# A change to a kernel

A Trainium2 kernel in raw Bass. Each change is traced through the code before it is run; then its result is given, and at the end why.

## The inputs

From the reference program:

~~~python
kernel_name = 'mk_vit_tower_d1_tok_img768_r4_b7b4ca'
~~~

The reference program's inputs, by name, type and shape:

~~~text
x: float32 [16, 3, 96, 96]
L0_tok_W: float32 [192, 768]
L0_tok_b: float32 [192]
L0_attn_w_in: float32 [192, 768]
L0_attn_b_in: float32 [768]
L0_attn_w_filt: float32 [64, 192]
L0_attn_b_filt: float32 [192]
L0_attn_w_short: float32 [192, 1, 3]
L0_attn_b_short: float32 [192]
L0_attn_w_out: float32 [192, 192]
L0_attn_b_out: float32 [192]
L0_ffn_router_w: float32 [192, 8]
L0_ffn_router_b: float32 [8]
L0_ffn_w1: float32 [8, 192, 288]
L0_ffn_b1: float32 [8, 288]
L0_ffn_w2: float32 [8, 288, 192]
L0_ffn_b2: float32 [8, 192]
~~~

## The kernel

This version passes the check below. Parts that the changes do not touch are left out, as marked.

~~~python
import math
import concourse.bass as bass
from concourse import mybir
from contextlib import ExitStack
D = 192
DA, DB = 128, 64
IMAGES, SEQ = 16, 36
TOK = IMAGES * SEQ
TT = [(s, min(128, TOK - s)) for s in range(0, TOK, 128)]
NT = len(TT)
PIX = 768
KP = PIX // 128
PAIRS = IMAGES // 2
PTOK = 2 * SEQ
POINTS = 54
PF = 2 * POINTS
HALF = TOK // 2
HIM = IMAGES // 2
TAPS = 64
E = 8
HID = 288
HC = E * HID // 128
UNITS = HC // 2
REST = 6
EXPERT = [u - (u > REST) for u in range(UNITS)]
GATE_COL = [(192, 128), (320, 128), (448, 128), (576, 128), (704, 64)]
P_BZA, P_BZB, P_BV1A, P_BV2A, P_BV2B, P_WSA, P_WSB, P_BSA, P_BSB, P_B1 = 0, 1, 2, 3, 4, 5, 8, 11, 12, 13
NPAR = P_B1 + HC
CHUNKS = [(0, 1), (2, 3, 4)]
EPS = 1e-5
W2_STEPS = {1: 3, 5: 4, 9: 5}
LOW_STEPS = {1: 0, 2: 1, 14: 4, 16: 5}
LN2_STEPS = {4: 2, 5: 3, 6: 4}
NORM_LAG = 4
ROUTE_STEP = 16
GATE_STEPS = {8: 0, 25: 1}
MERGE_STEP = 4
PIECES = 6
W1P = HC * 128 // PIECES
W2P = HC // PIECES
WARM = 8
ROOTED = 3
FIRST = (0, 3, KP)
GE_RING, RING = 5, 6
TR2_BANK = (4, 2, 4, 5, 4)
MERGE_BANK = (2, 3, 2, 3, 4)
TR2_LAG = 7
HIGH_LAG, DOWN_LAG, TAKE_LAG = 2, 5, 4
# ... lines 49 to 52 left out
def columns(pack):
    at, found = 0, {}
    for name, width in pack.items():
        found[name] = slice(at, at + width)
        at += width
    return found
def build(nc, xt, tokw, win, binx, rows128, rows65, rows108, late128, b2, w1, w2, c_sel, out):
    f32, f32r, u32 = mybir.dt.float32, mybir.dt.float32r, mybir.dt.uint32
    ALU, ACT, AX = mybir.AluOpType, mybir.ActivationFunctionType, mybir.AxisListType
    ctx = ExitStack()
    with ctx:
        def sb(name, shape, dt=f32):
            return ctx.enter_context(nc.sbuf_tensor(name, shape, dt))
        def sem(name):
            return ctx.enter_context(nc.semaphore(name))
# ... lines 68 to 77 left out
        at = columns(ROWS128)
        ident_s, par_s, iota_s, rb_s = (pk128[:, at[n]] for n in ("ident", "par", "iota", "rb"))
        rw_s = pk128[:, at["rw"]].rearrange("p (a e) -> p a e", a=2)
        at = columns(ROWS65)
        waug_s = pk65[:, at["waug"]]
        basis_s = pk65[:, at["basis"]].rearrange("p (a r) -> p a r", a=2)
        at = columns(ROWS108)
        fwd_s = pk108[:PTOK + 1, at["fwd"]]
        inv_s = pk108[:, at["inv"]].rearrange("p (a t) -> p a t", a=2)
        at = columns(LATE128)
        woa_s, wob_s = pkl[:, at["wo_a"]], pkl[:, at["wo_b"]]
        rw_hl = sb("rw_hl", [128, 2, 2, E], f32r)
        stage = sb("stage", [128, PIECES, 2 * W1P])
        w1_h = sb("w1_h", [128, 2, HC * 128], f32r)
        w1_l = sb("w1_l", [128, HC * 128], f32r)
        stage2 = sb("stage2", [128, PIECES, W2P * D])
        w2_hl = sb("w2_hl", [128, HC, 2, D], f32r)
        b2_s = sb("b2_s", [2 * E, D])
        b2_hl = sb("b2_hl", [128, 2, D], f32r)
        sel_r = sb("sel_r", [128, 2 * 128], f32r)
        eps_s = sb("eps_s", [128, 1])
        scrap = sb("scrap", [128, 4])
        minus_half = sb("minus_half", [128, 1])
        euler = sb("euler", [128, E * len(CHUNKS[-1])])
        idle = sb("idle", [128, 512], mybir.dt.bfloat16)
        h_s = sb("h_s", [128, NT, D])
        h2_s = sb("h2_s", [128, NT, D])
        st = [sb(f"st{n}", [128, NT, 6]) for n in range(2)]
        mv = [sb(f"mv{n}", [128, NT, 2]) for n in range(2)]
        sd = [sb(f"sd{n}", [128, NT]) for n in range(2)]
        rs = [sb(f"rs{n}", [128, NT]) for n in range(2)]
# ... lines 109 to 126 left out
        outer_s = sb("outer_s", [128, 4 * HALF])
        outer = [[[both[:(DA, DB)[k], (2 * k + tap) * HALF:(2 * k + tap + 1) * HALF] for tap in range(2)] for k in range(2)]
                 for both in (tokw_flat, outer_s[:, :])]
        lg = sb("lg", [128, NT, E])
        mx = sb("mx", [128, NT, E])
        ix = sb("ix", [128, NT, E], u32)
        ixf = sb("ixf", [128, NT, 2])
        dl = sb("dl", [128, NT, E])
        ex = sb("ex", [128, NT, E])
        m1 = sb("m1", [128, NT, E])
        m2 = sb("m2", [128, NT, E])
        mk = sb("mk", [128, NT, E])
        em = sb("em", [128, NT, E])
        se = sb("se", [128, NT])
        re = sb("re", [128, NT])
        gt = sb("gt", [128, NT, E])
        ghl = sb("ghl", [128, NT, 2 * E])
        gT = sb("gT", [128, NT * 128], f32r)
        CW = max(sum(TT[t][1] for t in ts) for ts in CHUNKS)
        ge = x_s[:, :GE_RING * CW].rearrange("p (r c) -> p r c", c=CW)
        gm = x_s[:, GE_RING * CW:(GE_RING + 2) * CW].rearrange("p (r c) -> p r c", c=CW)
        gmhl = sb("gmhl", [128, RING, 2 * CW], f32r)
        bank = [ctx.enter_context(nc.psum_tensor(f"bank{i}", [128, 512], f32)) for i in range(8)]
        ld_win, ld_128, ld_65, ld_108, ld_late, ld_b2, ld_binx, ld_sel, stored = map(
            sem, ["ld_win", "ld_128", "ld_65", "ld_108", "ld_late", "ld_b2", "ld_binx", "ld_sel", "stored"])
        ld_w1, ld_w2 = ([sem(f"ld_{n}_{q}") for q in range(PIECES)] for n in ("w1", "w2"))
        ld_x0, ld_tokw = ([sem(f"ld_{n}_{k}") for k in range(len(FIRST) - 1)] for n in ("x0", "tokw"))
        ld_x = [sem(f"ld_x{t}") for t in range(NT)]
        tok_done, spec_mm, tr_done, px_done, fwd_done, gate_mm, wo_done = map(
            sem, ["tok_done", "spec_mm", "tr_done", "px_done", "fwd_done", "gate_mm", "wo_done"])
        tr2_done, rt_done, gtr_done, up_done, gb_done, down_done, unit_done = map(
            sem, ["tr2_done", "rt_done", "gtr_done", "up_done", "gb_done", "down_done", "unit_done"])
        w1_first, win_hi, w1_hi, w2_hi, sm_hi, win_lo, sm_lo = map(
            sem, ["w1_first", "win_hi", "w1_hi", "w2_hi", "sm_hi", "win_lo", "sm_lo"])
        w1_lo, w2_lo = ([sem(f"{n}_lo_{q}") for q in range(PIECES)] for n in ("w1", "w2"))
        idle_set, powers_set, no_gates_set = sem("idle_set"), sem("powers_set"), sem("no_gates_set")
        b2_blank, sel_blank = sem("b2_blank"), sem("sel_blank")
        eps_set, lg_set, spec_ev, h_ready, h2_ready, ones_set = map(
            sem, ["eps_set", "lg_set", "spec_ev", "h_ready", "h2_ready", "ones_set"])
        xt_ready, nb_ready = sem("xt_ready"), sem("nb_ready")
        eps_added = [sem(f"eps_added{k}") for k in (1, 2)]
        stat, var_ready, sd_ready, rs_ready, xn_ready, hi_ready, split = (
            [sem(f"{n}{k}") for k in (1, 2)] for n in
            ("stat", "var_ready", "sd_ready", "rs_ready", "xn_ready", "hi_ready", "split"))
        px_ev, spec_mul, silu_done, gate_done, xs_mid, xs_step, yt_done = map(
            sem, ["px_ev", "spec_mul", "silu_done", "gate_done", "xs_mid", "xs_step", "yt_done"])
        inv_done, y_done = ([sem(f"{n}_{k}") for k in "ab"] for n in ("inv_done", "y_done"))
        lg_ev = [sem("lg_ev_0"), sem("lg_ev_1")]
        taken, half_taken = sem("taken"), sem("half_taken")
        mx_ready, dl_ready, ix_ready, best, exp_done, sum_ready, ghl_ready, gT_ready = map(
            sem, ["mx_ready", "dl_ready", "ix_ready", "best", "exp_done", "sum_ready", "ghl_ready", "gT_ready"])
        gelu_done, gm_done, gmh_done, gml_done = map(
            sem, ["gelu_done", "gm_done", "gmh_done", "gml_done"])
        steps = [(c, j) for c in range(len(CHUNKS)) for j in range(HC)]
        NS = len(steps)
        def rest_of(i):
            c, j = steps[i]
            return 2 * c + j % 2 if j // 2 == REST else None
        def taken_by(u):
            return sum(len(CHUNKS[v // UNITS]) for v in range(u + 1))
        def tile_order(c):
            return CHUNKS[c][-1:] + CHUNKS[c][:-1] if c else CHUNKS[c]
        def unit_bank(u, t):
            if stacks(t):
                return bank[4 + u % 2], 0
            if u == 2 * UNITS - 1 and t == CHUNKS[-1][1]:
                return bank[3], 0
            return bank[u % 2], (t - CHUNKS[u // UNITS][0]) * D
        def stacked(u, t):
            return stacks(t) and u < 2 * UNITS - 1
        def chunk_cols(c):
            s = TT[CHUNKS[c][0]][0]
            return s, sum(TT[t][1] for t in CHUNKS[c])
        def piece1(q):
            return stage[:, q, :].rearrange("p (a n) -> p a n", a=2)
        def piece2(q):
            return stage2[:, q, :].rearrange("p (j d) -> p j d", d=D)
        def transposed(b, rows):
            return bank[b][:, :256].rearrange("p (a c) -> p a c", a=2)[:, :, :rows]
        def stacks(t):
            return 2 * TT[t][1] <= 128
        def high_cols(c, t):
            s, n = TT[t]
            at = s - chunk_cols(c)[0]
            return slice(at, at + n)
        def low_cols(c, t):
            w, last = chunk_cols(c)[1], CHUNKS[c][-1]
            if not stacks(last):
                shift = w
            elif t == last:
                shift = TT[last][1]
            else:
                shift = w + TT[last][1]
            at = high_cols(c, t)
            return slice(at.start + shift, at.stop + shift)
        def tile_of(token):
            return token // 128
        block = ctx.enter_context(nc.Block())
        @block.sync
        def _(sp):
            def load_x(t):
                s, n = TT[t]
                c = slice(KP * s, KP * (s + n))
                sp.dma_start(x_s[:, c], xt[:, c]).then_inc(ld_x[t], 16)
# ... lines 231 to 240 left out
            for q in range(2):
                sp.dma_start(stage[:, q, :], w1[:, q, :]).then_inc(ld_w1[q], 16)
            sp.dma_start(pkl[:, :], late128).then_inc(ld_late, 16)
            sp.dma_start(b2_s[:, :], b2).then_inc(ld_b2, 16)
            for q in range(2, PIECES):
                sp.dma_start(stage[:, q, :], w1[:, q, :]).then_inc(ld_w1[q], 16)
            for q in range(PIECES):
                sp.dma_start(stage2[:, q, :], w2[:, q, :]).then_inc(ld_w2[q], 16)
            for c in range(len(CHUNKS)):
                for k, t in enumerate(tile_order(c)):
                    s, n = TT[t]
                    sp.wait_ge(taken, taken_by((c + 1) * UNITS - 2) + k + 1)
                    sp.dma_start(out[s:s + n, :], h2_s[:n, t, :]).then_inc(stored, 16)
            sp.wait_ge(stored, 16 * NT)
        @block.gpsimd
        def _(pool):
            g = nc.gpsimd
            g.memset(eps_s[:, :], EPS).then_inc(eps_set, 1)
            g.memset(lg[:, :, :], 0.0).then_inc(lg_set, 1)
            g.memset(minus_half[:, :], -0.5)
            g.memset(euler[:, :], math.e).then_inc(powers_set, 1)
            g.memset(b2_hl[:, :, :].bitcast(f32), 0.0).then_inc(b2_blank, 1)
            g.memset(sel_r[:, :].bitcast(f32), 0.0).then_inc(sel_blank, 1)
            g.memset(gT[:, :].bitcast(f32), 0.0).then_inc(no_gates_set, 1)
            def low_w1(q):
                if q == 0:
                    pool.wait_ge(w1_first, 1)
                else:
                    pool.wait_ge(w1_hi, q)
                c = slice(q * W1P, (q + 1) * W1P)
                g.tensor_tensor(w1_l[:, c], piece1(q)[:, 0], w1_h[:, 0, c].bitcast(f32), ALU.subtract).then_inc(w1_lo[q], 1)
                pool.wait_ge(w1_lo[q], 1)
                g.tensor_tensor(w1_h[64:128, 1, c], piece1(q)[64:128, 1], w1_h[64:128, 1, c].bitcast(f32),
                                ALU.subtract).then_inc(w1_lo[q], 1)
                pool.wait_ge(w1_lo[q], 2)
            def low_w2(q):
                pool.wait_ge(w2_hi, q + 1)
                c = slice(q * W2P, (q + 1) * W2P)
                g.tensor_tensor(w2_hl[:, c, 1, :], piece2(q), w2_hl[:, c, 0, :].bitcast(f32), ALU.subtract).then_inc(w2_lo[q], 1)
            def small_lows():
                pool.wait_ge(sm_hi, 2)
                g.tensor_tensor(rw_hl[:, 0, 1, :], rw_s[:, 0], rw_hl[:, 0, 0, :].bitcast(f32), ALU.subtract).then_inc(sm_lo, 1)
                pool.wait_ge(sm_lo, 1)
                g.tensor_tensor(rw_hl[64:128, 1, 0, :], rw_s[64:128, 1], rw_hl[64:128, 1, 0, :].bitcast(f32),
                                ALU.subtract).then_inc(sm_lo, 1)
                pool.wait_ge(sm_lo, 2)
                g.tensor_tensor(b2_hl[:2 * E, 1, :], b2_s[:, :], b2_hl[:2 * E, 0, :].bitcast(f32), ALU.subtract).then_inc(sm_lo, 1)
            def inverse_deviation(n, t):
                rows = TT[t][1]
                pool.wait_ge(eps_added[n], t - ROOTED + 1 if n == 0 else t + 1)
                g.tensor_tensor(rs[n][:rows, t:t + 1], mv[n][:rows, t, 1:2], minus_half[:rows, :], ALU.pow).then_inc(rs_ready[n], 1)
                if n == 1:
                    pool.wait_ge(rs_ready[n], t + 1)
                    g.tensor_scalar(nb[:rows, t:t + 1], mv[n][:rows, t, 0:1], rs[n][:rows, t:t + 1], -1.0, ALU.mult,
                                    ALU.mult).then_inc(nb_ready, 1)
            def exponentials(c):
                ts = CHUNKS[c]
                w = slice(ts[0], ts[-1] + 1)
                pool.wait_ge(dl_ready, c + 1)
                powers_of = euler[:, :len(ts) * E].rearrange("p (t e) -> p t e", e=E)
                g.tensor_tensor(ex[:, w, :], powers_of, dl[:, w, :], ALU.pow).then_inc(exp_done, 1)
            def short(h):
                im = slice(h * HIM, (h + 1) * HIM)
                for tap in range(2):
                    for k, xs in enumerate((xs_a, xs_b)):
                        sv = xs[:, :].rearrange("p (b l) -> p b l", l=SEQ)[:, im, :]
                        ov = outer[h][k][tap].rearrange("p (b l) -> p b l", l=SEQ)
                        if tap == 0:
                            pool.wait_ge(xs_mid, 2 * h + k + 1)
                            dst, src = sv[:, :, 1:], ov[:, :, :-1]
                        else:
                            pool.wait_ge(xs_step, 4 * h + k + 1)
                            dst, src = sv[:, :, :-1], ov[:, :, 1:]
                        g.tensor_tensor(dst, dst, src, ALU.add).then_inc(xs_step, 1)
            pool.wait_ge(sel_blank, 1)
            pool.dma_start(sel_r[:2 * E, :], c_sel).then_inc(ld_sel, 16)
            pool.wait_ge(ld_w1[0], 16)
            g.tensor_copy(w1_h[:, :, :W1P], piece1(0)).then_inc(w1_first, 1)
            pool.wait_ge(powers_set, 1)
            inverse_deviation(0, 3)
            pool.wait_ge(win_lo, 2)
            pool.dma_start(xp_s[PTOK:PTOK + 1, :, :], binx.partition_broadcast(PAIRS).rearrange("(o g) d -> o g d", o=1)).then_inc(ld_binx, 16)
            inverse_deviation(0, 4)
            low_w1(0)
            short(0)
            short(1)
            low_w1(2)
            inverse_deviation(1, 0)
            inverse_deviation(1, 1)
            small_lows()
            low_w1(4)
            low_w1(5)
            exponentials(0)
            low_w2(2)
            low_w2(3)
            inverse_deviation(1, 2)
# ... lines 337 to 340 left out
        def _(act):
# ... lines 342 to 344 left out
            act.dma_start(pk128[:, :], rows128).then_inc(ld_128, 16)
            def cut_high(dst, src, done):
                nc.scalar.activation(dst, src, ACT.Copy).then_inc(done, 1)
            def deviation(t):
                rows = TT[t][1]
                act.wait_ge(var_ready[0], t + 1)
                nc.scalar.activation(sd[0][:rows, t:t + 1], mv[0][:rows, t, 1:2], ACT.Sqrt,
                                     bias=eps_s[:rows, :]).then_inc(sd_ready[0], 1)
            def high_w1(q):
                act.wait_ge(ld_w1[q], 16)
                cut_high(w1_h[:, :, q * W1P:(q + 1) * W1P], piece1(q), w1_hi)
            def high_w2(q):
                act.wait_ge(ld_w2[q], 16)
                cut_high(w2_hl[:, q * W2P:(q + 1) * W2P, 0, :], piece2(q), w2_hi)
            def cut_tile(n, t, done, b):
                s, rows = TT[t]
                act.wait_ge(done, t + 1)
                nc.scalar.activation(xth[:, :, s:s + rows], transposed(b, rows), ACT.Copy).then_inc(hi_ready[n], 1)
            def keep(t, b):
                s, rows = TT[t]
                nc.scalar.activation(xt32[:, :, s:s + rows], transposed(b, rows), ACT.Copy).then_inc(xt_ready, 1)
            tables = [ACT.Sqrt, ACT.Silu, ACT.Gelu]
            def load_table(function):
                nc.scalar.activation(scrap[:, tables.index(function)][:, None], eps_s[:, :], function)
            def filter_spectrum():
                act.wait_ge(spec_mm, 1)
                nc.scalar.activation(spec_s[:, :, :], bank[5][:PF, :2 * D].rearrange("p (a d) -> p a d", a=2),
                                     ACT.Copy).then_inc(spec_ev, 1)
# ... lines 373 to 387 left out
            def taps(h):
                act.wait_ge(xt_ready, (3, NT)[h])
                if h == 0:
                    act.wait_ge(tok_done, NT)
                c = slice(h * HALF, (h + 1) * HALF)
                for k, (xs, x, w, bias, rows) in enumerate(((xs_a, xt32[:, 0], P_WSA, P_BSA, DA),
                                                            (xs_b, xt32[:DB, 1], P_WSB, P_BSB, DB))):
                    nc.scalar.activation(xs[:, c], x[:, c], ACT.Identity, bias=par_s[:rows, bias:bias + 1],
                                         scale=par_s[:rows, w + 1:w + 2])
                    nc.scalar.activation(outer[h][k][0], x[:, c], ACT.Copy, scale=par_s[:rows, w:w + 1])
                    nc.scalar.activation(outer[h][k][1], x[:, c], ACT.Copy, scale=par_s[:rows, w + 2:w + 3]).then_inc(xs_mid, 1)
            def normalise(t):
                rows = TT[t][1]
                act.wait_ge(nb_ready, t + 1)
                nc.scalar.activation(xn[:rows, t, :DA], h2_s[:rows, t, :DA], ACT.Identity, bias=nb[:rows, t:t + 1],
                                     scale=rs[1][:rows, t:t + 1]).then_inc(xn_ready[1], 1)
                nc.scalar.activation(xn[:rows, t, DA:].rearrange("p (a d) -> p a d", a=2),
                                     h2_s[:rows, t:t + 1, DA:].broadcast_to([rows, 2, DB]), ACT.Identity,
                                     bias=nb[:rows, t:t + 1], scale=rs[1][:rows, t:t + 1]).then_inc(xn_ready[1], 1)
            def project(p):
                act.wait_ge(px_done, p + 1)
                nc.scalar.activation(xp_s[:PTOK, 2 * p:2 * p + 2, :], bank[4][:PTOK, :2 * D].rearrange("p (a d) -> p a d", a=2),
                                     ACT.Copy).then_inc(px_ev, 1)
            def silu_a(h):
                act.wait_ge(gate_mm, 5 * h + 1)
                nc.scalar.activation(zs_a[:, h, :], bank[6 + (5 * h) % 2][:, :HALF], ACT.Silu,
                                     bias=par_s[:, P_BZA:P_BZA + 1]).then_inc(silu_done, 1)
            def silu_b(h):
                act.wait_ge(gate_mm, 5 * h + 2)
                nc.scalar.activation(zs_b[64:128, h, :], bank[6 + (5 * h + 1) % 2][0:64, :HALF], ACT.Silu,
                                     bias=par_s[0:64, P_BZB:P_BZB + 1]).then_inc(silu_done, 1)
            filter_spectrum()
# ... lines 420 to 426 left out
            keep(4, 2)
            taps(0)
            high_w1(1)
            project(2)
            silu_a(1)
            taps(1)
            high_w1(2)
            silu_b(1)
            project(3)
            act.wait_ge(ld_b2, 16)
            act.wait_ge(b2_blank, 1)
            cut_high(rw_hl[:, :, 0, :], rw_s, sm_hi)
            cut_high(b2_hl[:2 * E, 0, :], b2_s[:, :], sm_hi)
            load_table(ACT.Gelu)
            high_w1(3)
            normalise(0)
            high_w1(4)
            normalise(1)
            cut_tile(1, 0, tr2_done, TR2_BANK[0])
            cut_tile(1, 1, tr2_done, TR2_BANK[1])
            high_w1(5)
            high_w2(0)
            high_w2(1)
            high_w2(2)
            def gelu(i):
                c, j = steps[i]
                w = chunk_cols(c)[1]
                act.wait_ge(up_done, i + 1)
                if i >= GE_RING:
                    act.wait_ge(gml_done, i - GE_RING + 1)
                nc.scalar.activation(ge[:, i % GE_RING, :w], bank[6 + i % 2][:, :w], ACT.Gelu,
                                     bias=par_s[:, P_B1 + j:P_B1 + j + 1]).then_inc(gelu_done, 1)
            def high(i):
                w = chunk_cols(steps[i][0])[1]
                r = rest_of(i)
                if r is None:
                    act.wait_ge(gelu_done, i + 1)
                    src = ge[:, i % GE_RING, :w]
                else:
                    act.wait_ge(gm_done, r + 1)
                    src = gm[:, r % 2, :w]
                if i >= RING:
                    act.wait_ge(down_done, (i - RING) // 2 + 1)
                nc.scalar.activation(gmhl[:, i % RING, :w], src, ACT.Copy).then_inc(gmh_done, 1)
# ... lines 471 to 483 left out
        def _(dve):
# ... lines 485 to 487 left out
            def stats(n, tiles, src):
                for t in tiles:
                    rows = TT[t][1]
                    dve.wait_ge((h_ready, h2_ready)[n], t + 1)
                    v.bn_stats(st[n][:rows, t, :], src[:rows, t, :]).then_inc(stat[n], 1)
                for t in tiles:
                    rows = TT[t][1]
                    dve.wait_ge(stat[n], t + 1)
                    v.bn_aggr(mv[n][:rows, t, :], st[n][:rows, t, :]).then_inc(var_ready[n], 1)
                    if n == 1 or t >= ROOTED:
                        dve.wait_ge(var_ready[n], t + 1)
                        v.tensor_scalar(mv[n][:rows, t, 1:2], mv[n][:rows, t, 1:2], EPS, None, ALU.add).then_inc(eps_added[n], 1)
            def embed(t):
                rows = TT[t][1]
                dve.wait_ge(tok_done, t + 1)
                v.tensor_tensor(h_s[:rows, t, :], bank[t % 2][:rows, :D], tokb_s[:rows, :], ALU.add).then_inc(h_ready, 1)
                stats(0, (t,), h_s)
            def normalise(t):
                rows = TT[t][1]
                if t < ROOTED:
                    dve.wait_ge(sd_ready[0], t + 1)
                    v.reciprocal(rs[0][:rows, t:t + 1], sd[0][:rows, t:t + 1]).then_inc(rs_ready[0], 1)
                dve.wait_ge(rs_ready[0], t + 1)
                v.tensor_scalar(xn[:rows, t, :DA], h_s[:rows, t, :DA], mv[0][:rows, t, 0:1], rs[0][:rows, t:t + 1],
                                ALU.subtract, ALU.mult).then_inc(xn_ready[0], 1)
                v.tensor_scalar(xn[:rows, t, DA:].rearrange("p (a d) -> p a d", a=2),
                                h_s[:rows, t:t + 1, DA:].broadcast_to([rows, 2, DB]), mv[0][:rows, t, 0:1],
                                rs[0][:rows, t:t + 1], ALU.subtract, ALU.mult).then_inc(xn_ready[0], 1)
            def cut(n, t):
                s, rows = TT[t]
                c = slice(s, s + rows)
                dve.wait_ge(hi_ready[n], t + 1)
                if n == 0:
                    dve.wait_ge(xt_ready, t + 1)
                    src = xt32[:, :, c]
                else:
                    src = transposed(TR2_BANK[t], rows)
                v.tensor_tensor(xtl[:, :, c], src, xth[:, :, c].bitcast(f32), ALU.subtract).then_inc(split[n], 1)
            def low_w2(q):
                dve.wait_ge(w2_hi, q + 1)
                c = slice(q * W2P, (q + 1) * W2P)
                v.tensor_tensor(w2_hl[:, c, 1, :], piece2(q), w2_hl[:, c, 0, :].bitcast(f32), ALU.subtract).then_inc(w2_lo[q], 1)
            def low_w1(q):
                dve.wait_ge(w1_hi, q)
                c = slice(q * W1P, (q + 1) * W1P)
                v.tensor_tensor(w1_l[:, c], piece1(q)[:, 0], w1_h[:, 0, c].bitcast(f32), ALU.subtract).then_inc(w1_lo[q], 1)
                v.tensor_tensor(w1_h[64:128, 1, c], piece1(q)[64:128, 1], w1_h[64:128, 1, c].bitcast(f32),
                                ALU.subtract).then_inc(w1_lo[q], 1)
            def low_win_a():
                dve.wait_ge(win_hi, 1)
                v.tensor_tensor(win_l[:, :], win_s[:, 0, :], win_h[:, 0, :].bitcast(f32), ALU.subtract).then_inc(win_lo, 1)
            def low_win_b():
                dve.wait_ge(win_hi, 2)
                v.tensor_tensor(win_h[64:128, 1, :], win_s[64:128, 1, :], win_h[64:128, 1, :].bitcast(f32),
                                ALU.subtract).then_inc(win_lo, 1)
            def spectrum(p, parts=(0, 1)):
                dve.wait_ge(fwd_done, p + 1)
                dve.wait_ge(spec_ev, 1)
                for k in parts:
                    v.tensor_tensor(p_s[k][:, 2 * p:2 * p + 2, :], bank[5][:PF, :2 * D].rearrange("p (a d) -> p a d", a=2),
                                    spec_s[:, k:k + 1, :].broadcast_to([PF, 2, D]), ALU.mult).then_inc(spec_mul, 1)
            def gate_bank(h, m):
                return bank[6 + (5 * h + m) % 2]
            def first_gate_b(h):
                dve.wait_ge(silu_done, 2 * h + 2)
                v.scalar_tensor_tensor(u_b[:, h, :], gate_bank(h, 1)[64:128, :HALF], par_s[64:128, P_BZB:P_BZB + 1],
                                       zs_b[64:128, h, :], ALU.add, ALU.mult).then_inc(gate_done, 1)
            def first_gate_a(h):
                dve.wait_ge(gate_mm, 5 * h + 3)
                v.scalar_tensor_tensor(u_a[:, h, :], gate_bank(h, 2)[:, :HALF], par_s[:, P_BV1A:P_BV1A + 1],
                                       zs_a[:, h, :], ALU.add, ALU.mult).then_inc(gate_done, 1)
            def second_gate_a(h):
                dve.wait_ge(gate_mm, 5 * h + 4)
                dve.wait_ge(gate_done, 4 * h + 2)
                v.scalar_tensor_tensor(g_a[:, h, :], gate_bank(h, 3)[:, :HALF], par_s[:, P_BV2A:P_BV2A + 1],
                                       u_a[:, h, :], ALU.add, ALU.mult).then_inc(gate_done, 1)
            def second_gate_b(h):
                dve.wait_ge(gate_mm, 5 * h + 5)
                v.scalar_tensor_tensor(g_b[:, h, :], gate_bank(h, 4)[0:DB, :HALF], par_s[0:DB, P_BV2B:P_BV2B + 1],
                                       u_b[:, h, :], ALU.add, ALU.mult).then_inc(gate_done, 1)
            def mix(h, k):
                c = slice(h * HALF, (h + 1) * HALF)
                y, g, r = ((y_a, g_a, DA), (y_b, g_b, DB))[k]
                dve.wait_ge(inv_done[k], h + 1)
                dve.wait_ge(gate_done, 4 * h + 3 + k)
                v.tensor_tensor(y[:r, c], bank[k][:r, :HALF], g[:, h, :], ALU.mult).then_inc(y_done[k], 1)
            def add_short(h, k):
                c = slice(h * HALF, (h + 1) * HALF)
                yt, y, xs, r = ((yt_a, y_a, xs_a, DA), (yt_b, y_b, xs_b, DB))[k]
                dve.wait_ge(y_done[k], h + 1)
                dve.wait_ge(xs_step, 4 * h + 3 + k)
                v.tensor_tensor(yt[:r, c], y[:r, c], xs[:, c], ALU.add).then_inc(yt_done, 1)
            def residual(t):
                rows = TT[t][1]
                dve.wait_ge(wo_done, t + 1)
                v.tensor_tensor(h2_s[:rows, t, :], bank[MERGE_BANK[t]][:rows, :D], h_s[:rows, t, :],
                                ALU.add).then_inc(h2_ready, 1)
            def logits(c):
# ... lines 586 to 602 left out
                dve.wait_ge(mx_ready, ts[-1] + 1)
                v.tensor_tensor(dl[:, w, :], lg[:, w, :], mx[:, w, 0:1].broadcast_to([128, n, E]), ALU.subtract).then_inc(dl_ready, 1)
                for t in ts:
                    last = v.max_index(ix[:, t, :], mx[:, t, :], lg[:, t, :])
                last.then_inc(ix_ready, 1)
                dve.wait_ge(ix_ready, 2 * c + 1)
                v.tensor_copy(ixf[:, w, :], ix[:, w, 0:2]).then_inc(ix_ready, 1)
                dve.wait_ge(ix_ready, 2 * c + 2)
                iota = iota_s[:, None, :].broadcast_to([128, n, E])
                v.tensor_tensor(m1[:, w, :], iota, ixf[:, w, 0:1].broadcast_to([128, n, E]), ALU.is_equal).then_inc(best, 1)
                v.tensor_tensor(m2[:, w, :], iota, ixf[:, w, 1:2].broadcast_to([128, n, E]), ALU.is_equal).then_inc(best, 1)
                dve.wait_ge(best, 4 * c + 2)
                v.tensor_tensor(mk[:, w, :], m1[:, w, :], m2[:, w, :], ALU.add).then_inc(best, 1)
            def gate_values(c):
                ts = CHUNKS[c]
                n, w = len(ts), slice(ts[0], ts[-1] + 1)
                dve.wait_ge(exp_done, c + 1)
                v.reduce_sum(se[:, w], ex[:, w, :], axis=AX.X).then_inc(sum_ready, 1)
                dve.wait_ge(best, 4 * c + 3)
                v.tensor_tensor(em[:, w, :], ex[:, w, :], mk[:, w, :], ALU.mult).then_inc(best, 1)
                dve.wait_ge(sum_ready, 2 * c + 1)
                v.reciprocal(re[:, w], se[:, w]).then_inc(sum_ready, 1)
                dve.wait_ge(best, 4 * c + 4)
                dve.wait_ge(sum_ready, 2 * c + 2)
                v.tensor_tensor(gt[:, w, :], em[:, w, :], re[:, w, None].broadcast_to([128, n, E]), ALU.mult).then_inc(ghl_ready, 1)
                dve.wait_ge(ghl_ready, 3 * c + 1)
                v.tensor_copy(ghl[:, w, 0:E].bitcast(f32r), gt[:, w, :]).then_inc(ghl_ready, 1)
                dve.wait_ge(ghl_ready, 3 * c + 2)
                v.tensor_tensor(ghl[:, w, E:2 * E], gt[:, w, :], ghl[:, w, 0:E], ALU.subtract).then_inc(ghl_ready, 1)
            def gates_down(c):
                s, cols = chunk_cols(c)
                dve.wait_ge(no_gates_set, 1)
                dve.wait_ge(gtr_done, c + 1)
                v.tensor_copy(gT[:2 * E, s:s + cols], bank[3][:2 * E, :cols]).then_inc(gT_ready, 1)
            def weigh(i):
                r, w = rest_of(i), chunk_cols(steps[i][0])[1]
                dve.wait_ge(gelu_done, i + 1)
                dve.wait_ge(gb_done, r + 1)
                v.tensor_tensor(gm[:, r % 2, :w], bank[2 + r % 2][:, :w], ge[:, i % GE_RING, :w], ALU.mult).then_inc(gm_done, 1)
            def low(i):
                c = steps[i][0]
                ts = CHUNKS[c]
                dve.wait_ge(gmh_done, i + 1)
                r = rest_of(i)
                whole = ge[:, i % GE_RING] if r is None else gm[:, r % 2]
                for run in ((ts[:-1], ts[-1:]) if stacks(ts[-1]) else (ts,)):
                    src = slice(high_cols(c, run[0]).start, high_cols(c, run[-1]).stop)
                    dst = slice(low_cols(c, run[0]).start, low_cols(c, run[-1]).stop)
                    last = v.tensor_tensor(gmhl[:, i % RING, dst], whole[:, src],
                                           gmhl[:, i % RING, src].bitcast(f32), ALU.subtract)
                last.then_inc(gml_done, 1)
            def take_tile(u, t, part):
                n = TT[t][1]
                b, at = unit_bank(u, t)
                src, acc = b[part * n:(part + 1) * n, at:at + D], h2_s[:n, t, :]
                if u % UNITS == REST:
                    return v.tensor_tensor(acc, src, acc, ALU.add)
                e = EXPERT[u % UNITS]
                return v.scalar_tensor_tensor(acc, src, gt[:n, t, e:e + 1], acc, ALU.mult, ALU.add)
            def take(u):
                c = u // UNITS
                order = tile_order(c)
                dve.wait_ge(ghl_ready, 3 * c + 1)
                if u % UNITS:
                    dve.wait_ge(taken, taken_by(u - 1))
# ... lines 668 to 753 left out
        def _(pe):
            mm = nc.tensor.matmul
            def five(dst, rows, cols, n, w_h, w_l, x_side, start=True, stop=True):
                terms = ((xth[:, 0], w_h[:, 0]), (xth[:, 0], w_l), (xtl[:, 0], w_h[:, 0]),
                         (xth[:, 1], w_h[:, 1]), (xtl[:, 1], w_h[:, 1]))
                for k, (x, w) in enumerate(terms):
                    a, b = x[:, rows], w[:, cols]
                    if x_side == "moving":
                        a, b = b, a
                    last = mm(dst, a, b, start=start and k == 0, stop=stop and k == len(terms) - 1)
                return last
# ... lines 765 to 767 left out
            def filter_spectrum():
                pe.wait_ge(ld_65, 16)
                for k in range(2):
                    last = mm(bank[5][:PF, k * D:(k + 1) * D], basis_s[:, k, :], waug_s, start=True, stop=True)
                last.then_inc(spec_mm, 1)
            def embed(t):
                s, n = TT[t]
# ... lines 775 to 778 left out
                for k in range(KP):
# ... lines 780 to 782 left out
                    last = mm(bank[t % 2][:n, :D], x_s[:, KP * s + k * n:KP * s + (k + 1) * n], tokw_s[:, k, :],
                              start=k == 0, stop=k == KP - 1)
                last.then_inc(tok_done, 1)
            def transpose(n, t, b, done):
                rows = TT[t][1]
                pe.wait_ge(xn_ready[n], 2 * t + 2)
                if n == 0 and t >= 2:
                    pe.wait_ge(xt_ready, t - 1)
                if n == 1 and t == 0:
                    pe.wait_ge(px_ev, 4)
                if n == 1 and t == 1:
                    pe.wait_ge(h2_ready, 2)
                if n == 1 and t == 3:
                    pe.wait_ge(dl_ready, 1)
                if n == 1 and t >= 2:
                    pe.wait_ge(split[1], t - 1)
                dst = transposed(b, rows)
                nc.tensor.transpose(dst[:, 0], xn[:rows, t, 0:DA], ident_s[:rows, :rows])
                nc.tensor.transpose(dst[:, 1], xn[:rows, t, DA:], ident_s[:rows, :rows]).then_inc(done, 1)
            def project(p):
                pe.wait_ge(split[0], tile_of((2 * p + 2) * PTOK - 1) + 1)
                if p == 0:
                    pe.wait_ge(win_lo, 2)
                else:
                    pe.wait_ge(px_ev, p)
                for q in range(2):
                    g = 2 * p + q
                    last = five(bank[4][:PTOK, q * D:(q + 1) * D], slice(g * PTOK, (g + 1) * PTOK), slice(0, D), 0,
                                win_h, win_l, "stationary")
                last.then_inc(px_done, 1)
            def forward(p):
                pe.wait_ge(px_ev, p + 1)
                if p == 0:
                    pe.wait_ge(ld_binx, 16)
                    pe.wait_ge(ld_108, 16)
                    pe.wait_ge(spec_ev, 1)
                else:
                    pe.wait_ge(spec_mul, 2 * p)
                mm(bank[5][:PF, :2 * D], fwd_s, xp_s[:, 2 * p:2 * p + 2, :], start=True, stop=True).then_inc(fwd_done, 1)
            def gate(h, m):
                i = 5 * h + m
# ... lines 824 to 834 left out
                five(bank[6 + i % 2][:w, :HALF], slice(h * HALF, (h + 1) * HALF), slice(c0, c0 + w), 0,
                     win_h, win_l, "moving").then_inc(gate_mm, 1)
            def inverse(h, k, pairs=range(PAIRS // 2)):
                pe.wait_ge(spec_mul, 4 * (h + 1))
                if h == 0:
# ... lines 840 to 847 left out
                if g == PAIRS // 2 - 1:
                    last.then_inc(inv_done[k], 1)
            def merge(t):
                s, n = TT[t]
# ... lines 852 to 860 left out
                b = bank[MERGE_BANK[t]][:n, :D]
                mm(b, yt_a[:, s:s + n], woa_s, start=True, stop=False)
                mm(b, yt_b[:, s:s + n], wob_s, start=False, stop=True).then_inc(wo_done, 1)
            def logits(c):
                if c == 0:
                    pe.wait_ge(sm_lo, 3)
                    pe.wait_ge(spec_mul, 8)
                pe.wait_ge(split[1], CHUNKS[c][-1] + 1)
                for t in CHUNKS[c]:
                    s, n = TT[t]
                    dst = bank[5][:n, 2 * t * E:2 * (t + 1) * E]
                    mm(dst, xth[:, 0, s:s + n], rw_hl[:, 0, :, :], start=True, stop=False)
                    mm(dst[:, :E], xtl[:, 0, s:s + n], rw_hl[:, 0, 0, :], start=False, stop=False)
                    mm(dst[:, :E], xth[:, 1, s:s + n], rw_hl[:, 1, 0, :], start=False, stop=False)
                    last = mm(dst[:, :E], xtl[:, 1, s:s + n], rw_hl[:, 1, 0, :], start=False, stop=True)
                last.then_inc(rt_done, 1)
            def gates_across(c):
                pe.wait_ge(ghl_ready, 3 * c + 3)
                if c == 0:
                    pe.wait_ge(h2_ready, NT)
                else:
                    pe.wait_ge(gm_done, 2)
                s0 = chunk_cols(c)[0]
                for t in CHUNKS[c]:
                    s, n = TT[t]
                    last = nc.tensor.transpose(bank[3][:2 * E, s - s0:s - s0 + n], ghl[:n, t, :], ident_s[:n, :n])
                last.then_inc(gtr_done, 1)
            def up(i):
                c, j = steps[i]
                s, w = chunk_cols(c)
                if i == 0:
                    pe.wait_ge(gate_done, 8)
                if i >= 2:
                    pe.wait_ge(gelu_done, i - 1)
                if c == 0 and j % 3 == 0:
                    pe.wait_ge(w1_lo[j // 3], 2)
                five(bank[6 + i % 2][:, :w], slice(s, s + w), slice(j * 128, (j + 1) * 128), 1, w1_h, w1_l,
                     "moving").then_inc(up_done, 1)
            def spread(i):
                r, c = rest_of(i), steps[i][0]
                s, w = chunk_cols(c)
                if r == 0:
                    pe.wait_ge(ld_sel, 16)
                if r == 2:
                    pe.wait_ge(gm_done, 1)
                pe.wait_ge(gT_ready, c + 1)
                q = r % 2
                mm(bank[2 + q][:, :w], sel_r[:, q * 128:(q + 1) * 128], gT[:, s:s + w], start=True,
                   stop=True).then_inc(gb_done, 1)
            def down(u):
                c, k = u // UNITS, u % UNITS
# ... lines 912 to 916 left out
                if u < 2:
                    pe.wait_ge(y_done[u], 2)
                else:
                    pe.wait_ge(taken, taken_by(u - 2))
                if u == UNITS:
                    pe.wait_ge(dl_ready, 2)
                if k == REST:
                    pe.wait_ge(gT_ready, c + 1)
                    pe.wait_ge(no_gates_set, 1)
                for t in tile_order(c):
                    s, n = TT[t]
                    b, at = unit_bank(u, t)
                    acc, both = b[:n, at:at + D], b[:, at:at + D]
                    opens = True
                    if k == REST and stacked(u, t):
                        mm(both, gT[:, s:s + 2 * n], b2_hl[:, 0, :], start=True, stop=False)
                        mm(acc, gT[:, s:s + n], b2_hl[:, 1, :], start=False, stop=False)
                        opens = False
                    elif k == REST:
                        mm(acc, gT[:, s:s + n], b2_hl[:, 0, :], start=True, stop=False)
                        mm(acc, gT[:, s:s + n], b2_hl[:, 1, :], start=False, stop=False)
                        opens = False
                    for i in (2 * u, 2 * u + 1):
                        r, j, ends = i % RING, steps[i][1], i % 2 == 1
                        high, low = (gmhl[:, r, cols(c, t)] for cols in (high_cols, low_cols))
                        if not stacked(u, t):
                            mm(acc, high, w2_hl[:, j, 0, :], start=opens, stop=False)
                            mm(acc, high, w2_hl[:, j, 1, :], start=False, stop=False)
                            last = mm(acc, low, w2_hl[:, j, 0, :], start=False, stop=ends)
                        else:
                            stack = gmhl[:, r, high_cols(c, t).start:low_cols(c, t).stop]
                            if not ends:
                                mm(both, stack, w2_hl[:, j, 0, :], start=opens, stop=False)
                            mm(acc, high, w2_hl[:, j, 1, :], start=False, stop=False)
                            if ends:
                                last = mm(both, stack, w2_hl[:, j, 0, :], start=False, stop=True)
                        opens = False
                    if t != tile_order(c)[-1]:
                        last.then_inc(unit_done, 1)
                last.then_inc(down_done, 1)
            embed(0)
            embed(1)
# ... lines 959 to 1014 left out
def hidden_order():
    import numpy as np
    units = np.arange(E * HID).reshape(E, HID)
    whole = HID // 128 * 128
    return np.concatenate([units[:REST, :whole].reshape(-1), units[:, whole:].reshape(-1), units[REST:, :whole].reshape(-1)])
def constants():
# ... lines 1021 to 1038 left out
        rows, cols = slice(b * SEQ, (b + 1) * SEQ), slice(b * POINTS, (b + 1) * POINTS)
# ... lines 1040 to 1045 left out
    sel = np.tile((np.arange(E)[:, None] == expert[None, :]), (2, 1))
    made = dict(basis=basis.reshape(TAPS + 1, -1), fwd=fwd, inv=inv.reshape(PF, -1), ident=np.eye(128),
                iota=np.tile(np.arange(E), (128, 1)), sel=sel)
    return {n: np.ascontiguousarray(a, dtype=np.float32) for n, a in made.items()}
def kernel(x, L0_tok_W, L0_tok_b, L0_attn_w_in, L0_attn_b_in, L0_attn_w_filt, L0_attn_b_filt,
# ... lines 1051 to 1055 left out
    def split_rows(w, twice):
        return w[:DA], np.concatenate([w[DA:], w[DA:]]) if twice else w[DA:]
# ... lines 1058 to 1075 left out
    par[:, P_B1:] = a["L0_ffn_b1"].reshape(-1)[hidden].reshape(HC, 128).T
    wo_a, wo_b = split_rows(a["L0_attn_w_out"], False)
    wo_b = np.concatenate([wo_b, a["L0_attn_b_out"][None]])
    rw_a, rw_b = split_rows(a["L0_ffn_router_w"], True)
    w1 = np.stack(split_rows(a["L0_ffn_w1"].transpose(1, 0, 2).reshape(D, HC * 128)[:, hidden], True), 1)
    w1 = w1.reshape(128, 2, PIECES, W1P).transpose(0, 2, 1, 3).reshape(128, PIECES, 2 * W1P)
    const = constants()
    def pack(rows, layout, **parts):
        assert {n: p.shape[1] for n, p in parts.items()} == layout, (rows, layout)
        return np.concatenate([np.pad(p, ((0, rows - len(p)), (0, 0))) for p in parts.values()], 1)
    def all_rows(row):
        return np.tile(row, (128, 1))
    arrays = dict(
        xt=xt, tokw=np.concatenate([a["L0_tok_W"].T.reshape(KP, 128, D).transpose(1, 0, 2), all_rows(a["L0_tok_b"])[:, None]], 1), win=np.stack([win_a, win_b], 1), binx=b_in[:D],
        rows128=pack(128, ROWS128, ident=const["ident"], par=par, iota=const["iota"],
                     rb=all_rows(a["L0_ffn_router_b"]), rw=np.concatenate([rw_a, rw_b], 1)),
        rows65=pack(TAPS + 1, ROWS65, waug=np.concatenate([a["L0_attn_w_filt"], a["L0_attn_b_filt"][None]]),
                    basis=const["basis"]),
        rows108=pack(PF, ROWS108, fwd=const["fwd"], inv=const["inv"]),
        late128=pack(128, LATE128, wo_a=wo_a, wo_b=wo_b),
        b2=np.concatenate([a["L0_ffn_b2"]] * 2), w1=w1,
        w2=a["L0_ffn_w2"].reshape(HC * 128, D)[hidden].reshape(HC, 128, D).transpose(1, 0, 2).reshape(128, PIECES, W2P * D),
        c_sel=const["sel"])
    arrays = {k: np.ascontiguousarray(v) for k, v in arrays.items()}
    nc = bacc.Bacc("TRN2", target_bir_lowering=False, num_devices=1)
    args = [nc.dram_tensor(k, v.shape, mybir.dt.from_np(v.dtype), kind="ExternalInput").ap() for k, v in arrays.items()]
    out = nc.dram_tensor("out", (TOK, D), mybir.dt.float32, kind="ExternalOutput").ap()
    build(nc, *args, out)
    r = run_bass_kernel_spmd(nc, [arrays], core_ids=[0])
    return r.results[0]["out"].reshape(IMAGES, SEQ, D)
~~~

## The check

Each version is built for the chip and then run in the instruction-level simulator with its race detector on. The run must end, and the outputs must be finite and agree with the reference within bounds. A version can fail by a data race, a semaphore race, a deadlock, NaN or inf, wrong values, a read of memory that it has not written, or a refusal by the build. The simulator fills memory that was never written with NaN and refuses most reads of bytes that still belong to an earlier tile. The race detector takes semaphore waits and drains, with what follows from them, as order. Queue order serves between TensorE's matmuls and transposes, except in the row-tile case below; on another engine it does not order a compute instruction's write after an earlier compute instruction's read, whatever the distance. It also counts as data races, when nothing orders them, two engines on one PSUM bank and 32-partition quadrant, reads included; two matmuls from different row tiles of one tiling mode into one bank and quadrant; and two Pool instructions in which different Q7 cores both read or both write the same 16 partitions, the cores being counted from each operand's start partition. A wait on an engine's compute instruction covers its earlier compute instructions. Most reads of SBUF or PSUM bytes last written under another tensor's name are refused, padding included.

## Change 1, to the kernel above

~~~diff
--- before.py
+++ after.py
@@ -26,6 +26,8 @@
 GATE_COL = [(192, 128), (320, 128), (448, 128), (576, 128), (704, 64)]
 P_BZA, P_BZB, P_BV1A, P_BV2A, P_BV2B, P_WSA, P_WSB, P_BSA, P_BSB, P_B1 = 0, 1, 2, 3, 4, 5, 8, 11, 12, 13
 NPAR = P_B1 + HC
+GATE_LOW = 32
+GROWS = GATE_LOW + 2 * E
 CHUNKS = [(0, 1), (2, 3, 4)]
 EPS = 1e-5
 W2_STEPS = {1: 3, 5: 4, 9: 5}
@@ -92,8 +94,8 @@
         w1_l = sb("w1_l", [128, HC * 128], f32r)
         stage2 = sb("stage2", [128, PIECES, W2P * D])
         w2_hl = sb("w2_hl", [128, HC, 2, D], f32r)
-        b2_s = sb("b2_s", [2 * E, D])
-        b2_hl = sb("b2_hl", [128, 2, D], f32r)
+        b2_s = sb("b2_s", [GROWS, D])
+        b2_hl = sb("b2_hl", [128, D], f32r)
         sel_r = sb("sel_r", [128, 2 * 128], f32r)
         eps_s = sb("eps_s", [128, 1])
         scrap = sb("scrap", [128, 4])
@@ -140,7 +142,7 @@
         se = sb("se", [128, NT])
         re = sb("re", [128, NT])
         gt = sb("gt", [128, NT, E])
-        ghl = sb("ghl", [128, NT, 2 * E])
+        ghl = sb("ghl", [128, NT, 2 * GATE_LOW])
         gT = sb("gT", [128, NT * 128], f32r)
         CW = max(sum(TT[t][1] for t in ts) for ts in CHUNKS)
         ge = x_s[:, :GE_RING * CW].rearrange("p (r c) -> p r c", c=CW)
@@ -160,7 +162,7 @@
             sem, ["w1_first", "win_hi", "w1_hi", "w2_hi", "sm_hi", "win_lo", "sm_lo"])
         w1_lo, w2_lo = ([sem(f"{n}_lo_{q}") for q in range(PIECES)] for n in ("w1", "w2"))
         idle_set, powers_set, no_gates_set = sem("idle_set"), sem("powers_set"), sem("no_gates_set")
-        b2_blank, sel_blank = sem("b2_blank"), sem("sel_blank")
+        b2_blank, sel_blank, ghl_blank = sem("b2_blank"), sem("sel_blank"), sem("ghl_blank")
         eps_set, lg_set, spec_ev, h_ready, h2_ready, ones_set = map(
             sem, ["eps_set", "lg_set", "spec_ev", "h_ready", "h2_ready", "ones_set"])
         xt_ready, nb_ready = sem("xt_ready"), sem("nb_ready")
@@ -259,9 +261,10 @@
             g.memset(lg[:, :, :], 0.0).then_inc(lg_set, 1)
             g.memset(minus_half[:, :], -0.5)
             g.memset(euler[:, :], math.e).then_inc(powers_set, 1)
-            g.memset(b2_hl[:, :, :].bitcast(f32), 0.0).then_inc(b2_blank, 1)
+            g.memset(b2_hl[:, :].bitcast(f32), 0.0).then_inc(b2_blank, 1)
             g.memset(sel_r[:, :].bitcast(f32), 0.0).then_inc(sel_blank, 1)
             g.memset(gT[:, :].bitcast(f32), 0.0).then_inc(no_gates_set, 1)
+            g.memset(ghl[:, :, :], 0.0).then_inc(ghl_blank, 1)
             def low_w1(q):
                 if q == 0:
                     pool.wait_ge(w1_first, 1)
@@ -284,7 +287,9 @@
                 g.tensor_tensor(rw_hl[64:128, 1, 0, :], rw_s[64:128, 1], rw_hl[64:128, 1, 0, :].bitcast(f32),
                                 ALU.subtract).then_inc(sm_lo, 1)
                 pool.wait_ge(sm_lo, 2)
-                g.tensor_tensor(b2_hl[:2 * E, 1, :], b2_s[:, :], b2_hl[:2 * E, 0, :].bitcast(f32), ALU.subtract).then_inc(sm_lo, 1)
+                g.tensor_tensor(b2_hl[GATE_LOW:GROWS, :], b2_s[GATE_LOW:GROWS, :], b2_hl[GATE_LOW:GROWS, :].bitcast(f32),
+                                ALU.subtract).then_inc(sm_lo, 1)
+                pool.wait_ge(sm_lo, 3)
             def inverse_deviation(n, t):
                 rows = TT[t][1]
                 pool.wait_ge(eps_added[n], t - ROOTED + 1 if n == 0 else t + 1)
@@ -315,12 +320,14 @@
             pool.wait_ge(sel_blank, 1)
             pool.dma_start(sel_r[:2 * E, :], c_sel).then_inc(ld_sel, 16)
             pool.wait_ge(ld_w1[0], 16)
+            pool.wait_ge(xn_ready[0], 6)
             g.tensor_copy(w1_h[:, :, :W1P], piece1(0)).then_inc(w1_first, 1)
             pool.wait_ge(powers_set, 1)
             inverse_deviation(0, 3)
             pool.wait_ge(win_lo, 2)
             pool.dma_start(xp_s[PTOK:PTOK + 1, :, :], binx.partition_broadcast(PAIRS).rearrange("(o g) d -> o g d", o=1)).then_inc(ld_binx, 16)
             inverse_deviation(0, 4)
+            pool.wait_ge(xn_ready[0], 2 * NT)
             low_w1(0)
             short(0)
             short(1)
@@ -436,7 +443,7 @@
             act.wait_ge(ld_b2, 16)
             act.wait_ge(b2_blank, 1)
             cut_high(rw_hl[:, :, 0, :], rw_s, sm_hi)
-            cut_high(b2_hl[:2 * E, 0, :], b2_s[:, :], sm_hi)
+            cut_high(b2_hl[:GROWS, :], b2_s[:, :], sm_hi)
             load_table(ACT.Gelu)
             high_w1(3)
             normalise(0)
@@ -626,14 +633,19 @@
                 dve.wait_ge(sum_ready, 2 * c + 2)
                 v.tensor_tensor(gt[:, w, :], em[:, w, :], re[:, w, None].broadcast_to([128, n, E]), ALU.mult).then_inc(ghl_ready, 1)
                 dve.wait_ge(ghl_ready, 3 * c + 1)
-                v.tensor_copy(ghl[:, w, 0:E].bitcast(f32r), gt[:, w, :]).then_inc(ghl_ready, 1)
+                if c == 0:
+                    dve.wait_ge(ghl_blank, 1)
+                pairs = ghl[:, w, :].rearrange("p t (a r) -> p t a r", a=2)
+                v.tensor_copy(pairs[:, :, :, 0:E].bitcast(f32r),
+                              gt[:, w, None, :].broadcast_to([128, n, 2, E])).then_inc(ghl_ready, 1)
                 dve.wait_ge(ghl_ready, 3 * c + 2)
-                v.tensor_tensor(ghl[:, w, E:2 * E], gt[:, w, :], ghl[:, w, 0:E], ALU.subtract).then_inc(ghl_ready, 1)
+                v.tensor_tensor(pairs[:, :, :, E:2 * E], gt[:, w, None, :].broadcast_to([128, n, 2, E]),
+                                pairs[:, :, :, 0:E], ALU.subtract).then_inc(ghl_ready, 1)
             def gates_down(c):
                 s, cols = chunk_cols(c)
                 dve.wait_ge(no_gates_set, 1)
                 dve.wait_ge(gtr_done, c + 1)
-                v.tensor_copy(gT[:2 * E, s:s + cols], bank[3][:2 * E, :cols]).then_inc(gT_ready, 1)
+                v.tensor_copy(gT[:GROWS, s:s + cols], bank[3][:GROWS, :cols]).then_inc(gT_ready, 1)
             def weigh(i):
                 r, w = rest_of(i), chunk_cols(steps[i][0])[1]
                 dve.wait_ge(gelu_done, i + 1)
@@ -883,7 +895,7 @@
                 s0 = chunk_cols(c)[0]
                 for t in CHUNKS[c]:
                     s, n = TT[t]
-                    last = nc.tensor.transpose(bank[3][:2 * E, s - s0:s - s0 + n], ghl[:n, t, :], ident_s[:n, :n])
+                    last = nc.tensor.transpose(bank[3][:GROWS, s - s0:s - s0 + n], ghl[:n, t, :GROWS], ident_s[:n, :n])
                 last.then_inc(gtr_done, 1)
             def up(i):
                 c, j = steps[i]
@@ -928,13 +940,9 @@
                     b, at = unit_bank(u, t)
                     acc, both = b[:n, at:at + D], b[:, at:at + D]
                     opens = True
-                    if k == REST and stacked(u, t):
-                        mm(both, gT[:, s:s + 2 * n], b2_hl[:, 0, :], start=True, stop=False)
-                        mm(acc, gT[:, s:s + n], b2_hl[:, 1, :], start=False, stop=False)
-                        opens = False
-                    elif k == REST:
-                        mm(acc, gT[:, s:s + n], b2_hl[:, 0, :], start=True, stop=False)
-                        mm(acc, gT[:, s:s + n], b2_hl[:, 1, :], start=False, stop=False)
+                    if k == REST:
+                        width, rows = (2 * n, both) if stacked(u, t) else (n, acc)
+                        mm(rows, gT[:, s:s + width], b2_hl[:, :], start=True, stop=False)
                         opens = False
                     for i in (2 * u, 2 * u + 1):
                         r, j, ends = i % RING, steps[i][1], i % 2 == 1
@@ -1093,7 +1101,8 @@
                     basis=const["basis"]),
         rows108=pack(PF, ROWS108, fwd=const["fwd"], inv=const["inv"]),
         late128=pack(128, LATE128, wo_a=wo_a, wo_b=wo_b),
-        b2=np.concatenate([a["L0_ffn_b2"]] * 2), w1=w1,
+        b2=np.concatenate([a["L0_ffn_b2"]] * 2 + [np.zeros((GATE_LOW - 2 * E, D))] + [a["L0_ffn_b2"]] * 2).astype(np.float32),
+        w1=w1,
         w2=a["L0_ffn_w2"].reshape(HC * 128, D)[hidden].reshape(HC, 128, D).transpose(1, 0, 2).reshape(128, PIECES, W2P * D),
         c_sel=const["sel"])
     arrays = {k: np.ascontiguousarray(v) for k, v in arrays.items()}
~~~

### Trace

1. Hunks in diff order.
 - New constants: `GATE_LOW = 32`, `GROWS = 48`.
 - `b2_s` goes from 16 to 48 rows; `b2_hl` loses its middle axis (`[128, D]`); `ghl` becomes `[128, NT, 64]`.
 - New semaphore `ghl_blank`; Pool memset of `ghl`; the `b2_hl` memset is reshaped.
 - `small_lows` subtracts on partitions 32..47 in place and waits `sm_lo` 3.
 - Pool gains waits on `xn_ready[0]` at 6 and at `2 * NT` = 10.
 - ACT cuts 48 rows of `b2`.
 - `gate_values` writes two copies of high and low gates; `gates_down` copies 48 rows of bank 3; `gates_across` transposes 48 columns.
 - `down` uses one bias matmul instead of two.
 - Host array `b2` becomes 48 rows.

2. Bias algebra. Per tile, `ghl` columns are: 0..7 high, 8..15 low, 16..31 zero, 32..39 high, 40..47 low. After the transpose these are the rows of `gT`. `b2_hl` rows 0..15 hold rounded b2 twice, 16..31 zero, 32..47 the residue twice. The product over 128 rows is (gh+gl)·bh + (gh+gl)·bl. The old sum took the residue from `b2_hl[:, 1]` at rows 0..15 against the same gates, so both give the same value.

3. Host shape. Two `(8, 192)` blocks give 16 rows, zeros give 16, two more give 16, so 48, which equals `b2_s`. `astype(np.float32)` undoes any widening from `np.zeros`. The DMA fills every row that ACT reads.

4. Does `b2_hl` have unwritten bytes under the K=128 matmul? The memset writes all 128 rows. ACT waits `b2_blank` and `ld_b2`, then writes rows 0..47, including zeros at 16..31. Pool waits `sm_hi` 2 and rewrites 32..47. Rows 48..127 stay zero. PE reaches the data after `pe.wait_ge(sm_lo, 3)` in `logits(0)`; gates for the REST unit depend on those logits, so the bias matmul is later.

5. Does the partition-32 Pool instruction set two Q7 cores on the same 16 partitions? Counted from the operand's start, core 0 handles 32..47, whereas an instruction starting at 0 gives those to core 2. The GPSIMD page of the Trainium skill warns that consecutive Pool instructions do not hold the cores together. Before it stands `pool.wait_ge(sm_lo, 2)`, which covers all earlier Pool compute instructions; after it stands the new `pool.wait_ge(sm_lo, 3)`, ahead of `low_w1(4)`. Both neighbours are fenced. Reading and writing the same elements is elementwise and in place, as `w1_h[64:128, 1, c]` is handled.

6. `ghl` initialisation. Columns 16..31 of each tile are written only by the Pool memset. DVE waits `ghl_blank` 1 at c = 0 before its first write, so Pool's write is ordered ahead of the copy. PE waits `ghl_ready` 3c+3, raised by DVE after that wait, so the zero columns are ordered for PE too. At c = 1 the earlier DVE wait still stands. The transpose reads `:GROWS`; columns 48..63 are never read.

7. Gate writes, c = 0: n = 2, `pairs` is `[128, 2, 2, 32]`, the target `[128, 2, 2, 8]`; the source `gt[:, w, None, :]` broadcasts with step 0. c = 1: n = 3. That is three free dimensions. Is it legal for `tensor_tensor`? The skill speaks of three 3-D patterns for one of its layouts and takes partitions apart from the step/count pairs, so three free dimensions fit. The subtract reads the high copies after `ghl_ready` 3c+2. Increments per chunk remain three, so `3 * c + 1..3` still count 1,2,3 and 4,5,6.

8. Bank 3. The transposes now write 48 partitions, quadrants 0 and 1; columns 0..255 at c = 0 and 0..319 at c = 1. Could quadrant 1 meet another engine? At c = 0 PE waits `h2_ready` NT, so residual reads of bank 3 are over. At c = 1 it waits `gm_done` 2, after `weigh` has read all partitions of bank 3 for r = 1. DVE reads after `gtr_done`; the next writer, `spread`, waits `gT_ready`. The old partners already touched all quadrants, so these waits are wide enough. All transposes start at partition 0, so no separate row tiles appear; tile 4 with 64 rows uses the same origin.

9. `gT`. Rows 0..47 are written by DVE after `no_gates_set`; 48..127 remain zero. `spread` contracts all rows with `sel_r`, whose rows 16..127 are zero from its memset, so the new rows 32..47 contribute finite times zero. The broadcast gates are unchanged.

10. `down`. For tile 4, s = 512, n = 64, `width` = 128: columns 512..639, within 640; 576..639 are zero. `rows` is `both`, opened with `start=True`, covering all partitions that later stacked matmuls add to. For the other case `rows` is `acc`, width n. The removed second matmul carried no wait. Later terms have `start=False`, since `opens` is False. Lines 912 to 916 are left out; nothing there is altered.

11. New Pool waits as possible deadlock. `xn_ready[0]` is raised only by DVE `normalise`, twice per tile, 10 in all. Value 6 needs tiles 0..2, whose inverse roots come from ACT `sd` and DVE `reciprocal`; of Pool they need only the early `eps_s` memset. Pool's `inverse_deviation(0, 3)` comes after 6, and tile 3's normalise follows it. Value 10 needs tiles 3 and 4; both `inverse_deviation(0, 3)` and `(0, 4)` are issued before that wait, as is the `binx` DMA that `forward(0)` needs.

12. Does anything ahead of value 10 need `low_w1(0)` or `short`? `w1_lo[0]` is awaited by `up(0)`, and `xs_step` by `add_short`, both far later. `short(0)` itself awaits `xs_mid` from `taps(0)`, behind `keep(4, 2)`, which already depends on tile 4's normalise. So 10 adds no new loop. For 6, a loop would arise if DVE put work that depends on what Pool issues after that wait, such as tile 3's normalise or a `spectrum`, before tile 2's normalise; the full DVE issue order is left out, and no printed line suggests it.

13. Space: `ghl` grows 960 bytes per partition, `b2_hl` shrinks 768, so 192 net. The total cannot be formed, because several allocations are left out.

14. Weighing. Data, order and counts close. The riskiest new access is the Pool subtract at partition 32, closed by `pool.wait_ge(sm_lo, 3)` and the wait for 2 before it; next is the Pool wait at 6, resting on unprinted DVE order. The expectation is that the version passes.

Verdict before the run: it passes the check (chance of passing: 88 in 100).

### Result

The version passed the check. It also gave the right result on a Trainium2 chip.

## Why change 1 passed

A near version failed with a data race:

~~~text
RaceCondition: Serialization hazard (Pool instruction with Q7 core 0 reading SBUF partitions 32-47 then Pool instruction with Q7 core 2 reading SBUF partitions 32-47): the earlier instruction is Pool instruction #37 and engine Pool is only synchronized with Pool instructions through #36 when the current instruction issues; two Q7 cores both reading, or both writing, the same 16 SBUF partitions at the same time can corrupt data and hang the Pool engine (seen on trn2 hardware). Make the Pool engine wait for the earlier instruction's completion before it issues the current one.
Earlier instruction:
[cut]
~~~

From that version to this one:

~~~diff
--- before.py
+++ after.py
@@ -290,4 +290,5 @@
                 g.tensor_tensor(b2_hl[GATE_LOW:GROWS, :], b2_s[GATE_LOW:GROWS, :], b2_hl[GATE_LOW:GROWS, :].bitcast(f32),
                                 ALU.subtract).then_inc(sm_lo, 1)
+                pool.wait_ge(sm_lo, 3)
             def inverse_deviation(n, t):
                 rows = TT[t][1]
~~~

The place most likely to break is the Pool subtract into `b2_hl[GATE_LOW:GROWS, :]`. Its operands start at partition 32, so Q7 core 0 serves partitions 32-47. The next Pool instruction with operands starting at partition 0 gives those same partitions to core 2. In program order that is likely the first subtract of `low_w1(4)`, which reads `piece1(q)[:, 0]` over all 128 partitions; the message's text for the second instruction is cut.

The line that keeps this right is `pool.wait_ge(sm_lo, 3)`, placed directly after the subtract that raises `sm_lo` to 3. The near version differs only by lacking it. Its message says Pool is synchronized only through #36 while instruction #37 (core 0 reading 32-47) is still open when core 2 reads 32-47. #37 is likely this subtract, since the missing wait is the one on its completion.

On the other side, `pool.wait_ge(sm_lo, 2)` closes the preceding `rw_hl[64:128, 1, 0, :]` subtract before the new one issues. The rule, two Q7 cores both reading or both writing the same 16 partitions, comes from the message and the stated check; the GPSIMD page of the Trainium skill adds that consecutive Pool instructions are no barrier between cores. In the passing kernel before the change, the `b2_hl` subtract started at partition 0, so cores and partitions matched those of its successor.

The trace in hindsight. The forecast was right. Step 5 decided it: it named the core shift at start partition 32 and both fences, `pool.wait_ge(sm_lo, 2)` and the new wait for 3, and the near version's message confirms the second. Step 9 holds too: the new rows 32..47 meet zero rows of `sel_r`, and rows 0..15 count through `sel_r` as they did before. The recounts hold: 48 rows, 960 minus 768 = 192 bytes, `xn_ready[0]` at 10, `ghl_ready` 1 to 6, columns 512..639 of 640. Step 12 rested on the left-out DVE order for the wait at 6, and step 13 could form no total; the pass settles both, as well as step 7's operand shape.

To carry over. When a change moves a Pool compute instruction's operands to a nonzero start partition, recount which Q7 core serves which partitions and check that a semaphore wait that covers the earlier instruction's completion, or an explicit drain, separates it from both Pool neighbours touching those partitions.
